# A change to a kernel

A Trainium2 kernel in raw Bass. Each change is traced through the code before it is run; then its result is given, and at the end why.

## The inputs

From the reference program:

~~~python
kernel_name = 'mk_perceiver_d4_seqx_r8_a6d029'
~~~

The reference program's inputs, by name, type and shape:

~~~text
x: float32 [32, 32, 128]
ctx_1024: float32 [32, 257, 128]
fside_Bx16xSxS2_0: float32 [32, 16, 32, 257]
mask_BxS2_bk1: bool [32, 257]
L0_xattn_Wk: float32 [128, 128]
L0_xattn_Wv: float32 [128, 128]
L0_xattn_bv: float32 [128]
L0_xattn_Wq: float32 [128, 128]
L0_xattn_bq: float32 [128]
L0_xattn_Wo: float32 [128, 128]
L0_xattn_bo: float32 [128]
L0_attn_Wq: float32 [128, 128]
L0_attn_Wk: float32 [128, 128]
L0_attn_Wv: float32 [128, 128]
L0_attn_Wg: float32 [128, 128]
L0_attn_Wo: float32 [128, 128]
L0_attn_gamma: float32 [128]
L0_attn_beta: float32 [128]
L0_ffn_Wg: float32 [128, 8]
L0_ffn_Ws1: float32 [128, 256]
L0_ffn_Ws3: float32 [128, 256]
L0_ffn_Ws2: float32 [256, 128]
L0_ffn_We1: float32 [8, 128, 256]
L0_ffn_We3: float32 [8, 128, 256]
L0_ffn_We2: float32 [8, 256, 128]
L1_xattn_Wq: float32 [128, 1024]
L1_xattn_Wkv: float32 [128, 2048]
L1_xattn_Wo: float32 [1024, 128]
L1_xattn_bo: float32 [128]
L1_attn_wq: float32 [128, 128]
L1_attn_wk: float32 [32, 128]
L1_attn_wv: float32 [32, 128]
L1_attn_wo: float32 [128, 128]
L1_ffn_gate_w: float32 [128, 4]
L1_ffn_gate_b: float32 [4]
L1_ffn_dp_w1: float32 [128, 64]
L1_ffn_dp_b1: float32 [64]
L1_ffn_dp_w2: float32 [64, 1]
L1_ffn_dp_b2: float32 [1]
L1_ffn_ew1: float32 [4, 128, 256]
L1_ffn_eb1: float32 [4, 256]
L1_ffn_ew2: float32 [4, 256, 128]
L1_ffn_eb2: float32 [4, 128]
L2_xattn_Wq: float32 [128, 128]
L2_xattn_Wk: float32 [128, 128]
L2_xattn_Wv: float32 [128, 128]
L2_xattn_Wo: float32 [128, 128]
L2_xattn_W1: float32 [512, 128]
L2_xattn_b1: float32 [512]
L2_xattn_W2: float32 [128, 512]
L2_xattn_b2: float32 [128]
L2_xattn_g1: float32 [128]
L2_xattn_be1: float32 [128]
L2_xattn_g2: float32 [128]
L2_xattn_be2: float32 [128]
L2_attn_Wq: float32 [128, 128]
L2_attn_bq: float32 [128]
L2_attn_Wk: float32 [128, 128]
L2_attn_bk: float32 [128]
L2_attn_Wv: float32 [128, 128]
L2_attn_bv: float32 [128]
L2_attn_Wo: float32 [128, 128]
L2_attn_bo: float32 [128]
L2_attn_rel_bias: float32 [32, 16]
L2_attn_W1: float32 [128, 128]
L2_attn_b1: float32 [128]
L2_attn_W2: float32 [128, 128]
L2_attn_b2: float32 [128]
L2_ffn_Wg: float32 [4, 128, 4]
L2_ffn_bg: float32 [4, 4]
L2_ffn_W1: float32 [4, 128, 512]
L2_ffn_b1: float32 [4, 512]
L2_ffn_W2: float32 [4, 512, 128]
L2_ffn_b2: float32 [4, 128]
L3_xattn_Wq: float32 [128, 128]
L3_xattn_bq: float32 [128]
L3_xattn_Wk: float32 [128, 128]
L3_xattn_bk: float32 [128]
L3_xattn_Wv: float32 [128, 128]
L3_xattn_bv: float32 [128]
L3_xattn_Wo: float32 [128, 128]
L3_xattn_bo: float32 [128]
L3_attn_W_qkv: float32 [384, 128]
L3_attn_W_proj: float32 [128, 128]
L3_attn_b_proj: float32 [128]
L3_attn_ln_gamma: float32 [128]
L3_attn_ln_beta: float32 [128]
L3_attn_spatial_centers: float32 [128, 2]
L3_ffn_U1: float32 [128, 32]
L3_ffn_V1: float32 [32, 512]
L3_ffn_b1: float32 [512]
L3_ffn_U2: float32 [512, 32]
L3_ffn_V2: float32 [32, 128]
L3_ffn_b2: float32 [128]
~~~

## The kernel

This version passes the check below. Parts that the changes do not touch are left out, as marked.

~~~python
from contextlib import ExitStack
import concourse.bass as bass
from concourse import mybir
F32 = mybir.dt.float32
I32 = mybir.dt.int32
ALU = mybir.AluOpType
ACT = mybir.ActivationFunctionType
AX = mybir.AxisListType.X
P = 128
B = 32
S = 32
NT = B * S // P
TOK = B * S
KEYS = 257
KPAD = 260
H = 16
HG = 4
DK = 8
FQ = P + 1
DH1 = 64
UNIT = 256
# ... lines 22 to 27 stand in the diff
    groups = {
# ... lines 29 to 66 left out
    def up(self, name, k=1):
        self.n[name] = self.n.get(name, 0) + k
        return self.value(name)
# ... lines 70 to 83 left out
def perceiver(nc, ctxT, ctxN, fside, mask, wpack, wrows, l1x_w, units, relb, x_in, out):
    ctx = ExitStack()
    with ctx:
        def sb(name, shape, dt=F32):
# ... lines 88 to 95 left out
        ZT = sb("ZT", [P, TOK])
        OT = sb("OT", [P, TOK])
        ACC = sb("ACC", [P, NT, P])
        ACCB = sb("ACCB", [P, NT, P])
        CTX = sb("CTX", [P, 2, 2592])
        WB = sb("WB", [P, 2, WCOLS])
# ... lines 102 to 104 left out
        SM = sb("SM", [P, 1456])
# ... lines 106 to 111 stand in the diff
        def w(name):
            a, n = SPANS[name]
            return W[:, a:a + n]
        def row(name):
            return RB[:, ROWS.index(name), :]
        def rows_t(name, nt=NT):
            return row(name).unsqueeze(1).broadcast_to([P, nt, P])
        def flat_rows(name):
            return row(name).unsqueeze(1).broadcast_to([P, NT, P])
        def col(name, n=1):
            a = SPANS["cols"][0] + COLS[name]
            return W[:, a:a + n]
        def ar(a, n):
            return AR[:, a:a + n]
# ... lines 126 to 128 left out
        names = """act_ran dve_ran pool_ran
# ... lines 130 to 147 left out
            ck_ready ck_taken ck_taken_d ck_taken_p cq_ready cq_taken  cv_ready cv_taken c_vb_ready
# ... lines 149 to 155 stand in the diff
        l0_at = lambda s: CTX[:, s % 6, 0:l0_size] if s % 6 < 2 else ar(7172 + l0_size * (s % 6 - 2), l0_size)
# ... lines 157 to 159 left out
        l0_qp = ar(0, TOK)
        l0_qt = ar(TOK, TOK)
        l0_p = [ar(2048 + KEYS * k, KEYS) for k in range(4)]
# ... lines 163 to 199 left out
        x_u = ar(10004, 96).rearrange("p (h n) -> p h n", h=3)
# ... lines 201 to 206 stand in the diff
        c_last = SM[0:32, 924:1052]
# ... lines 208 to 212 left out
        c_q = ar(0, TOK)
# ... lines 214 to 223 left out
        c_rt = ACCB[:, 0:4, :].rearrange("p t n -> p (t n)")
# ... lines 225 to 227 left out
        r_by_bucket = ACCB[:, 0, :].rearrange("p (m k) -> p m k", m=4)
# ... lines 229 to 242 stand in the diff
        tile_of = lambda a: lambda t: a[:, t, :]
# ... lines 244 to 246 left out
        f_pt = ar(3072, TOK)
# ... lines 248 to 264 left out
        def _(sp):
            seen = Tally(sp)
            sp.dma_start(X[:, :, :], x_in).then_inc(sig["x_landed"], 16)
            a, cols = SPANS["group_first"]
            sp.dma_start(W[:, a:a + cols], wpack[:, a:a + cols]).then_inc(sig["w_first"], 16)
            sp.dma_start(c_last, ctxN[:, 2 * P:KEYS, 0:P].rearrange("b j f -> b (j f)"))\
                .then_inc(sig["last_landed"], 16)
            def load_units(layer, trips=1):
                u0, nu = FF_UNITS[layer]
                if seen.n.get("down_ready"):
                    sp.wait_ge(sig["down_ready"], seen.up("down_ready", 0))
                def load(u, q, free):
                    if free:
                        sp.wait_ge(sig["down_ready"], seen.up("down_ready", 2))
# ... lines 279 to 303 left out
            def l0_load(s):
                if s >= 6:
                    sp.wait_ge(sig["l0s_u"], s - 5)
                if s >= L0_TURNED:
                    src = ctxT[4 * s:4 * s + 4, :, :].rearrange("j p k -> p j k")
                    sp.dma_start(l0_cT[s], src).then_inc(sig[f"keys_landed{s - L0_TURNED}"], 16)
                src = ctxN[4 * s:4 * s + 4, 0:2 * P, :].rearrange("j (p c) f -> p j (c f)", c=2)
                sp.dma_start(l0_cn[s].rearrange("p j c f -> p j (c f)"), src)                    .then_inc(sig[f"l0_rows_landed{s % 6}"], 16)
            for s in range(L0X_STEPS):
                l0_load(s)
            sp.wait_ge(sig["w_l0"], 16)
            load_units("l0f")
            def l1_load(b, k, free):
                if free:
                    sp.wait_ge(sig["yu_ready"], seen.up("yu_ready"))
                    sp.wait_ge(sig["yl_ready"], seen.up("yl_ready"))
                d = sig[f"ctx_landed{k}"]
                sp.dma_start(c_T[k], ctxT[bass.ds(b, 1), :, :].rearrange("j p k -> (j p) k")).then_inc(d, 16)
                src = ctxN[bass.ds(b, 1), 0:2 * P, :].rearrange("j (c p) f -> (j p) c f", c=2)
                sp.dma_start(c_N[k], src).then_inc(d, 16)
                src = ctxN[bass.ds(b, 1), 2 * P:KEYS, :].rearrange("j p f -> (j p) f").broadcast_to([P, FQ])
                sp.dma_start(y_last[k], src).then_inc(d, 16)
# ... lines 326 to 328 left out
            sp.wait_ge(sig["l0s_u"], L0X_STEPS)
# ... lines 330 to 333 left out
            def x_load(b, k, free, with_bias):
                if free:
                    sp.wait_ge(sig["xmax"], seen.up("xmax", 2))
                    sp.wait_ge(sig["xs_ready"], seen.up("xs_ready", 2))
                d = sig[f"ctx_landed{k}"]
                sp.dma_start(c_T[k], ctxT[bass.ds(b, 1), :, :].rearrange("j p k -> (j p) k")).then_inc(d, 16)
                if with_bias:
                    src = fside[bass.ds(b, 1), :, :].rearrange("j (g p) k -> (j p) g k", g=HG)
                    sp.dma_start(c_F[k], src).then_inc(d, 16)
# ... lines 343 to 349 left out
            sp.wait_ge(sig["yu_ready"], seen.up("yu_ready", 0))
            x_loads(True)
            load_units("l2x")
            def kv_load(b0, n, name):
                slot = kv_slot(b0)
                dst = CTX[:, :, :].rearrange("p a n -> p (a n)")[:, KPAD * slot:KPAD * (slot + n)]
                sp.dma_start(dst.rearrange("p (j k) -> p j k", j=n), ctxT[b0:b0 + n, :, :].rearrange("j p k -> p j k"))\
                    .then_inc(sig[name], 16)
            sp.wait_ge(sig["xmax"], seen.up("xmax", 0))
# ... lines 359 to 370 stand in the diff
                sp.dma_start(*to_tokens(u)).then_inc(sig["pair_out_landed"], 16)
            load_units("l2f")
            sp.wait_ge(sig["kv_ready"], 48)
            for b in range(LIVE):
                x_load(b, b % 4, b >= 4, False)
            load_units("l3f")
            sp.wait_ge(sig["w_l3"], 16)
            u0, v2 = FF_UNITS["l3f"][0], SPANS["l3f_v2"][0]
            for c in range(4):
                r = slice(32 * c, 32 * c + 32)
                src = units[u0 + c // 2:u0 + c // 2 + 1, 0:32, P * (c % 2):P * (c % 2) + P]
                sp.dma_start(V1R[r, :], src.rearrange("u p n -> (u p) n")).then_inc(sig["rank_landed"], 16)
                if c:
                    sp.dma_start(W[r, v2:v2 + P], wpack[0:32, v2:v2 + P]).then_inc(sig["rank_landed"], 16)
            for a, b, ready, k in ((0, 4, "out_d", 1), (4, 6, "out_a", 1), (6, 8, "out_d", 2)):
                sp.wait_ge(sig[ready], k)
                sp.dma_start(out[:, a:b, :], X[:, a:b, :]).then_inc(sig["out_landed"], 16)
            sp.wait_ge(sig["out_landed"], 48)
        @block.tensor
        def _(pe):
            seen = Tally(pe)
            bank = lambda k: PS[:, k, :]
# ... lines 393 to 402 left out
            def keep_clock(k, times, cols=512):
                for _ in range(times):
                    pe.matmul(PS[:, k, 0:cols], ident, W[:, 0:cols], start=True, stop=True, skip_group_check=True)
            def half_taken(hh):
                name = ("turned_a", "turned_d")[hh]
                pe.wait_ge(sig[name], seen.up(name))
# ... lines 409 to 420 left out
            def project(src, weight, halves=None):
                for t in range(NT):
                    if halves and t % 4 == 0:
                        halves(t // 4)
                    m = pe.matmul(PS[:, 6 + t // 4, 128 * (t % 4):128 * (t % 4) + 128],
                                  src[:, P * t:P * t + P], weight, start=False, stop=True, skip_group_check=True)
                    if t % 4 == 3:
                        m.then_inc(sig["proj_ready"], 1)
# ... lines 429 to 431 left out
                def up(q, hh, first=False):
                    if hh == 0:
                        pe.wait_ge(sig[f"unit_landed{q}"], seen.up(f"unit_landed{q}", 16))
                    for c in range(2):
                        if not first:
                            pe.wait_ge(sig["h_ready"], seen.up("h_ready"))
                        m = pe.matmul(bank(2 * c), WB[:, q, 128 * c:128 * c + 128],
                                      src[:, 512 * hh:512 * hh + 512], start=True, stop=True)
                        if gated:
                            m = pe.matmul(bank(2 * c + 1), WB[:, q, UNIT + 128 * c:UNIT + 128 * c + 128],
                                          src[:, 512 * hh:512 * hh + 512], start=True, stop=True)
                        m.then_inc(sig["up_ready"], 1)
# ... lines 444 to 735 left out
            def taken(*names):
                for name in names:
                    pe.wait_ge(sig[name], seen.up(name))
# ... lines 739 to 747 left out
            def c_scores(half, groups, query, causal=False):
                for tt in range(4):
                    for b in range(4):
                        for g in groups:
                            r = slice(32 * g, 32 * g + 32)
                            n = 16 * half + 4 * tt + b
                            m = pe.matmul(c_out_at(half, b, g)[:, P * tt:P * tt + P], query(n)[r],
                                          c_kb[r, P * n:P * n + P], start=not causal, stop=True,
# ... lines 756 to 762 stand in the diff
                    m = pe.transpose(PS[:, u if to is None else to, P * tt:P * tt + P], c_p[u][:, P * tt:P * tt + P],
# ... lines 764 to 773 left out
            def c_weigh(u):
# ... lines 775 to 786 left out
                if u % 4 == 2:
                    m.then_inc(sig["c_values"], 1)
# ... lines 789 to 809 left out
            def self_attention(q, k, v, o, wrote, causal, bias=None):
# ... lines 811 to 818 left out
                def keys(bank_k, part):
# ... lines 820 to 858 left out
                if bias:
                    pe.wait_ge(sig["bias_ready"], bias)
# ... lines 861 to 872 left out
            def kv_project(b, k):
                pe.matmul(PS[:, k, 0:KEYS], w("l3x_k"), kv_T[kv_slot(b)][:, 0:KEYS], start=True, stop=True)\
                    .then_inc(sig["kv_ready"], 1)
                for c in range(2):
                    m = pe.matmul(PS[:, k + 1, P * c:P * c + P], kv_T[kv_slot(b)][:, P * c:P * c + P], w("l3x_v"),
                                  start=True, stop=True)
                m.then_inc(sig["kv_ready"], 1)
# ... lines 880 to 918 stand in the diff
                c_turn(0)
# ... lines 920 to 960 left out
            def cross(kname, vname, biased, src, bias=None):
# ... lines 962 to 1038 left out
                def x_stored(b):
                    q = b % 2
                    keys = kv_k(b) if b >= LIVE else None
# ... lines 1042 to 1056 left out
                if biased:
                    x_four(first=True)
                    seen.loop(B // 4 - 2, {f"ctx_landed{k}": 32 for k in range(4)} |
                              {"xmax": 8, "xexp": 16, "xsum_spread": 8, "xt_ready": 12} |
                              {k: 4 for k in "xk_taken xv_taken xqb xpt_a xpt_d".split()}, lambda i: x_four())
                    x_four(last=True)
                    x_turn(1, 0, last=True)
                    x_turn(1, 1, last=True)
# ... lines 1065 to 1072 stand in the diff
                    x_turn(1, 1, last=True)
                    x_pv(2, values=kv_v(B - 2))
                    x_pv(3, values=kv_v(B - 1))
                seen.up("xt_ready", 3)
                seen.up("xmax", 2 if biased else 2 * B)
                if bias:
                    pe.wait_ge(sig["bias_ready"], bias)
# ... lines 1080 to 1094 left out
            wide(2, w("l2a_q"), XNT, True).then_inc(sig["lin_ready"], 1)
            wide(4, w("l2a_k"), XNT).then_inc(sig["lin_ready"], 1)
            wide(6, w("l2a_v"), XNT).then_inc(sig["lin_ready"], 1)
            pair_attention()
            pe.wait_ge(sig["c_pt_taken"], 16)
            pe.wait_ge(sig["sum_ready"], 1)
# ... lines 1101 to 1122 stand in the diff
                turn(XN) if r == 0 else turn(ACC, "down_used")
                src = XNT if r == 0 else ZT
                def gates():
                    for t in range(NT):
                        m = pe.matmul(PS[:, 6, 4 * t:4 * t + 4], src[:, P * t:P * t + P],
# ... lines 1128 to 1133 stand in the diff
            pe.wait_ge(sig["w_l3"], 16)
# ... lines 1135 to 1137 left out
            project(OT, w("l3x_o"))
            keep_clock(2, 1)
            self_attention("l3a_q", "l3a_k", 1, "l3a_o", 5, False, 10)
            turn(XN)
            for hh in range(2):
                half_taken(hh)
                pe.matmul(bank(2 + hh), VW[:, 3, :], XNT[:, 512 * hh:512 * hh + 512], start=True, stop=True)\
                    .then_inc(sig["lin_ready"], 1)
# ... lines 1146 to 1156 left out
            pe.wait_ge(sig["rank_landed"], 16 * 7)
# ... lines 1158 to 1197 left out
        def _(act):
            seen = Tally(act)
            def f(o, i, fn=ACT.Identity, **k):
                return act.activation(o, i, fn, **k)
# ... lines 1202 to 1232 left out
            def ff(layer, gates=None, between=None):
                gated, fn, _ = LAYERS_FF[layer]
                nu = FF_UNITS[layer][1]
                def half(q, hh, landed=False):
# ... lines 1237 to 1244 left out
                    for c in range(2):
# ... lines 1246 to 1248 left out
                        f(f_h[hh][:, c, :], PS[:, 2 * c, :], fn,
                                 bias=WB[:, q, 3 * UNIT + c:3 * UNIT + c + 1]).then_inc(sig["h_ready"], 1)
# ... lines 1251 to 1437 left out
            def c_weighed(half):
                act.wait_ge(sig["c_values"], seen.up("c_values"))
                act.copy(c_un[half], PS[:, 4 * half, :]).then_inc(sig["c_un_taken"], 1)
                act.wait_ge(sig["c_un_taken"], seen.up("c_un_taken"))
            def self_attention(scale, second_norm=False):
                norm(carried_tile, XN)
                turned(XNT[:, :])
                if second_norm:
                    act.wait_ge(sig["second_var"], 1)
                    f(second, second, ACT.Sqrt, bias=eps_col).then_inc(sig["second_std"], 1)
# ... lines 1448 to 1451 left out
                for half in range(2):
# ... lines 1453 to 1457 left out
                    f(c_q[:, 512 * half:512 * half + 512], PS[:, 4, :], scale=scale).then_inc(sig["cq_taken"], 1)
# ... lines 1459 to 1462 left out
                for hh, name in enumerate(("x_half_a", "x_half_d")):
                    act.copy(flat(X)[:, 512 * hh:512 * hh + 512], PS[:, 6 + hh, :]).then_inc(sig[name], 1)
# ... lines 1465 to 1493 left out
            def entropy():
                act.wait_ge(sig["gate_entropy"], seen.up("gate_entropy"))
                f(g_z[:, 2, :], g_z[:, 1, :], ACT.Exp, scale=-1.0).then_inc(sig["gate_act"], 1)
                act.wait_ge(sig["gate_act"], seen.up("gate_act"))
# ... lines 1498 to 1506 stand in the diff
                    act.wait_ge(sig["xk_ready"], seen.up("xk_ready"))
                    f(x_k[k % 2], PS[:, 0, 0:KEYS], bias=col(bk) if bk else 0.0).then_inc(sig["xk_taken"], 1)
# ... lines 1509 to 1559 left out
            turned(ZT[:, :], LAYERS_FF["l2x"][1], scale=z_scale, bias=z_shift)
# ... lines 1561 to 1564 left out
            act.wait_ge(sig["lin_ready"], seen.up("lin_ready"))
# ... lines 1566 to 1590 stand in the diff
                name = "ck_taken" if h else "act_ran"
# ... lines 1592 to 1603 left out
            act.wait_ge(sig["c_out"], 4)
# ... lines 1605 to 1619 stand in the diff
                f(g_e[:, 0:32], g_e[:, 0:32], ACT.Exp).then_inc(sig["gate_act"], 1)
                act.wait_ge(sig["gate_act"], seen.up("gate_act"))
                prepare(LAYERS_FF["l2f"][1])
            for r in range(4):
                turned(XNT[:, :] if r == 0 else ZT[:, :], LAYERS_FF["l2f"][1])
# ... lines 1625 to 1631 left out
            act.wait_ge(sig["lin_ready"], seen.up("lin_ready"))
            seen.up("lin_ready")
            act.copy(f_pt[:, 0:512], PS[:, 2, :]).then_inc(sig["lin_taken"], 1)
            act.wait_ge(sig["lin_taken"], seen.up("lin_taken"))
            for hh in range(2):
                for c in range(4):
                    act.wait_ge(sig["up_ready"], seen.up("up_ready"))
                    f(r_h[hh][c], PS[:, r_up[hh][c], :], LAYERS_FF["l3f"][1],
                      bias=WB[:, c // 2, 3 * UNIT + c % 2:3 * UNIT + c % 2 + 1]).then_inc(sig["h_ready"], 1)
                    act.wait_ge(sig["h_ready"], seen.up("h_ready"))
            act.wait_ge(sig["down_ready"], seen.up("down_ready", 2))
            act.copy(ZT[:, 512:768], PS[:, 5, 0:256]).then_inc(sig["turned_a"], 1)
            act.wait_ge(sig["turned_a"], seen.up("turned_a"))
            act.wait_ge(sig["proj_ready"], 2 * 9 + 2)
            act.copy(flat(X)[:, 512:768], PS[:, 7, 0:256]).then_inc(sig["out_a"], 1)
            act.wait_ge(sig["out_a"], 1)
        @block.vector
        def _(dve):
            seen = Tally(dve)
            def tt(o, a, b, op):
                return dve.tensor_tensor(o, a, b, op)
# ... lines 1653 to 1725 left out
                dve.tensor_reduce(g_m, rk, AX, ALU.add).then_inc(sig["dve_ran"], 1)
# ... lines 1727 to 1735 left out
                dve.tensor_reduce(g_m, gl, AX, ALU.max).then_inc(sig["dve_ran"], 1)
# ... lines 1737 to 1739 left out
            def ff(layer, into=ACC, middle=None):
                gated, _, weighed = LAYERS_FF[layer]
                u0, nu = FF_UNITS[layer]
                def hidden(hh):
# ... lines 1744 to 1895 left out
                dve.tensor_scalar(lq[:, t4, :], PS[:, b4, 0:256], 0.0, None, ALU.max).then_inc(sig["dve_ran"], 1)
# ... lines 1897 to 1907 left out
            dve.tensor_reduce(r1, qk.rearrange("p (m d) -> p m d", d=DK), AX, ALU.add).then_inc(sig["dve_ran"], 1)
# ... lines 1909 to 1913 left out
            dve.tensor_reduce(r2, qs.rearrange("p (m d) -> p m d", d=DK), AX, ALU.add).then_inc(sig["dve_ran"], 1)
            dve.wait_ge(sig["dve_ran"], seen.up("dve_ran"))
            dve.tensor_scalar(r2, r2, 1e-6, None, ALU.add).then_inc(sig["dve_ran"], 1)
# ... lines 1917 to 1939 left out
            dve.tensor_copy(g_l, g_e).then_inc(sig["dve_ran"], 1)
            dve.wait_ge(sig["dve_ran"], seen.up("dve_ran"))
            rank_gates(8, w("rank_low8"))
            dve.tensor_scalar(g_rank, g_rank, 2.0, None, ALU.is_lt).then_inc(sig["dve_ran"], 1)
# ... lines 1944 to 1946 left out
                dve.tensor_scalar(f_w[:, :, 0:8], f_w[:, :, 0:8], 1.0 / 3.0, None, ALU.mult).then_inc(sig["dve_ran"], 1)
# ... lines 1948 to 1955 left out
            dve.tensor_scalar(y_hi, MK[:, :, :], 10.0, -5.0, ALU.mult, ALU.add).then_inc(sig["dve_ran"], 1)
# ... lines 1957 to 2015 left out
                dve.tensor_reduce(c_max[u], src, AX, ALU.max).then_inc(sig["dve_ran"], 1)
# ... lines 2017 to 2043 left out
            def c_values(k, halves=(0, 1)):
                for half in halves:
                    dve.wait_ge(sig["cv_ready"], seen.up("cv_ready"))
                    dve.transpose(c_vc[:, 512 * half:512 * half + 512], PS[:, k + half, :]).then_inc(sig["cv_taken"], 1)
                    dve.wait_ge(sig["cv_taken"], seen.up("cv_taken"))
            def attend(pairs=False, then=None):
                if not pairs:
# ... lines 2051 to 2058 left out
                    c_values(2)
                    seen.up("x_half_d")
                    if then:
                        then()
# ... lines 2063 to 2069 stand in the diff
                c_sums(7)
                c_close(1, pairs)
# ... lines 2072 to 2090 left out
            dve.tensor_scalar(z(1), z(0), -1.0, None, ALU.mult).then_inc(sig["dve_ran"], 1)
# ... lines 2092 to 2094 left out
            dve.tensor_scalar(z(0), z(0), 0.0, None, ALU.max).then_inc(sig["dve_ran"], 1)
# ... lines 2096 to 2099 left out
            dve.tensor_scalar(z(0), z(0), 0.5, 1.0 / 1.5, ALU.subtract, ALU.mult).then_inc(sig["dve_ran"], 1)
            dve.wait_ge(sig["dve_ran"], seen.up("dve_ran"))
            dve.tensor_scalar(z(0), z(0), 0.0, 1.0, ALU.max, ALU.min).then_inc(sig["dve_ran"], 1)
            dve.wait_ge(sig["dve_ran"], seen.up("dve_ran"))
            dve.tensor_scalar(z(0), z(0), 3.0, 1.0, ALU.mult, ALU.add).then_inc(sig["dve_ran"], 1)
            dve.wait_ge(sig["dve_ran"], seen.up("dve_ran"))
            dve.tensor_scalar(z(1), z(0), 1.5, 1.0, ALU.is_ge, ALU.add).then_inc(sig["dve_ran"], 1)
            dve.wait_ge(sig["dve_ran"], seen.up("dve_ran"))
            dve.tensor_scalar(z(4), z(0), 2.5, None, ALU.is_gt).then_inc(sig["dve_ran"], 1)
# ... lines 2109 to 2111 left out
            dve.tensor_scalar(z(4), z(0), 3.5, None, ALU.is_ge).then_inc(sig["dve_ran"], 1)
# ... lines 2113 to 2116 left out
            tt(rk, rk, z(1).unsqueeze(2).broadcast_to([P, NT, 4]), ALU.is_lt).then_inc(sig["dve_ran"], 1)
# ... lines 2118 to 2130 left out
            def cross(biased, bv):
                dve.wait_ge(sig["last_ready"], seen.up("last_ready"))
                if biased:
                    dve.tensor_copy(z_scale, PS[:, 7, P:P + 1]).then_inc(sig["dve_ran"], 1)
                    dve.tensor_copy(z_shift, PS[:, 7, 2 * P:2 * P + 1]).then_inc(sig["dve_ran"], 1)
# ... lines 2136 to 2220 left out
                if bv:
                    dve.tensor_scalar(OT[:, :], OT[:, :], col(bv), None, ALU.add).then_inc(sig["x_out"], 1)
# ... lines 2223 to 2232 left out
            tt(flat(ACC), PSF[:, 3072:4096], flat_rows("l2x_b2"), ALU.add).then_inc(sig["acc_ready"], 1)
# ... lines 2234 to 2247 left out
            stats(tile_of(X), range(4, NT))
# ... lines 2249 to 2269 stand in the diff
            seen.up("dve_ran")
            for h in (2, 3):
                name = "ck_taken_d" if h == 3 else "dve_ran"
# ... lines 2273 to 2291 stand in the diff
                if hh == 0:
# ... lines 2293 to 2302 left out
            dve.tensor_copy(flat(ACC), flat(XN)).then_inc(sig["dve_ran"], 1)
# ... lines 2304 to 2314 left out
                dve.tensor_scalar(g_rank[:, 0:32], g_rank[:, 0:32], 2.0, None, ALU.is_lt).then_inc(sig["dve_ran"], 1)
# ... lines 2316 to 2336 left out
                dve.wait_ge(sig["second_root"], 1)
# ... lines 2338 to 2344 stand in the diff
            dve.tensor_copy(ZT[:, 0:512], PS[:, 4, :]).then_inc(sig["down_used"], 1)
# ... lines 2346 to 2349 left out
            dve.tensor_copy(ZT[:, 768:1024], PS[:, 4, 0:256]).then_inc(sig["down_used"], 1)
# ... lines 2351 to 2355 left out
        def _(pool):
# ... lines 2357 to 2364 left out
            def bias(name):
# ... lines 2366 to 2375 left out
            for g in ("l0", "l1", "l2", "l3"):
                a, cols = SPANS["group_" + g]
                if g == "l1":
                    pool.dma_start(RB[:, 1:, :], wrows[:, 1:, :].rearrange("a r n -> (a) r n")
                                   .broadcast_to([P, len(ROWS) - 1, P])).then_inc(sig["rows_landed"], 16)
# ... lines 2381 to 2385 left out
            for j in range(4):
                pool.dma_start(r_raw[32 * j:32 * j + 32], relb.broadcast_to([32, 512])).then_inc(sig["relb_landed"], 16)
# ... lines 2388 to 2539 left out
            bias("l2x_be2")
# ... lines 2541 to 2543 left out
            pool.wait_ge(sig["z_scaled"], 1)
# ... lines 2545 to 2560 stand in the diff
                pool.tensor_scalar(keys[:, :, h], of, w("mask4")[:, h:h + 1], None, ALU.mult)\
                    .then_inc(sig["ck_taken_p" if h == 3 else "pool_ran"], 1)
                if h < 3:
                    seen.up("pool_ran")
            pool.wait_ge(sig["ck_taken_p"], 1)
# ... lines 2566 to 2572 stand in the diff
                    pool.wait_ge(sig["turned"], 2 * 16)
                    pool.tensor_tensor(X[:, :, :], X[:, :, :], ACC[:, :, :], ALU.add).then_inc(sig["sum_ready"], 1)
# ... lines 2575 to 2577 left out
            bias("l3x_bo")
            spread(True)
            normed(16)
            pool.tensor_tensor(x_shift, row("l3a_lnb"), row("l3a_bp"), ALU.add).then_inc(sig["pool_ran"], 1)
# ... lines 2582 to 2600 left out
def kernel(**inputs):
# ... lines 2602 to 2608 left out
    def put(name, m):
        at, n = SPANS[name]
        m = np.asarray(m)
        wp[:m.shape[0], at:at + m.shape[1]] = m
# ... lines 2613 to 2634 left out
    put("l1f_gate", a["L1_ffn_gate_w"])
    put("l1f_dp1", a["L1_ffn_dp_w1"])
    put("l1f_dp2", a["L1_ffn_dp_w2"])
    for c in "qkvo":
        put("l2x_" + c, a["L2_xattn_W" + c].T)
        put("l3x_" + c, a["L3_xattn_W" + c].T)
    by_feature = np.arange(P).reshape(16, 8).T.reshape(-1)
# ... lines 2642 to 2648 stand in the diff
    put("onehot", np.tile(one_hot_buckets().reshape(32, 1024), (4, 1)))
    put("l2f_gate", np.concatenate(list(a["L2_ffn_Wg"]), 1))
    for i, c in enumerate("qkv"):
        put("l3a_" + c, a["L3_attn_W_qkv"][128 * i:128 * i + 128].T)
    put("l3a_o", a["L3_attn_W_proj"].T)
    put("l3f_u1", a["L3_ffn_U1"])
    put("l3f_v2", a["L3_ffn_V2"])
# ... lines 2656 to 2745 left out
~~~

## The check

Each version is built for the chip and then run in the instruction-level simulator with its race detector on. The run must end, and the outputs must be finite and agree with the reference within bounds. A version can fail by a data race, a semaphore race, a deadlock, NaN or inf, wrong values, a read of memory that it has not written, or a refusal by the build. The simulator fills memory that was never written with NaN and refuses most reads of bytes that still belong to an earlier tile.

## Change 1, to the kernel above

~~~diff
--- before.py
+++ after.py
@@ -22,6 +22,7 @@
 WCOLS = 3 * UNIT + 2
 LN_EPS = 1e-5
 LIVE = 8
+KV_EARLY = 8
 KV = 513
 L0X_STEPS = B // 4
 def weight_plan():
@@ -106,6 +107,8 @@
         AR = sb("AR", [P, 24624])
         MK = sb("MK", [P, 3, B], I32)
         VW = sb("VW", [P, 4, P])
+        dram = nc.dram_tensor("pair_dram", (3, P, TOK), F32, kind="Internal").ap()
+        pair_dram = [dram[k] for k in range(3)]
         V1R = sb("V1R", [P, P])
         PS = ctx.enter_context(nc.psum_tensor("PS", [P, 8, 512], F32))
         PSF = PS[:, :, :].rearrange("p b n -> p (b n)")
@@ -149,7 +152,7 @@
             c_scores c_shift c_exp c_rec c_turned c_pt_taken c_values c_un_taken c_spread c_rec_turned c_rec_taken c_select c_out
             second_var second_std second_root
             kv_ready kv_taken kv_taken_a
-            pair_staged pair_staged_d pair_v pair_q pair_landed pair_out_landed pair_pool bias_turned bias_taken_r rank_landed""".split()
+            pair_staged pair_staged_d pair_sent pair_sent_k pair_landed pair_v pair_out_landed pair_out_pool bias_turned rank_landed""".split()
         sig = {n: ctx.enter_context(nc.semaphore(n)) for n in names}
         block = ctx.enter_context(nc.Block())
         l0_size = 4 * KPAD + 8 * FQ
@@ -201,6 +204,11 @@
         x_at = lambda g: 256 * (g % 2) + P * (g // 2)
         x_bank = lambda g: 2 + 2 * (g % 2) + g // 2
         kv_T = [CTX[:, :, :].rearrange("p a n -> p (a n)")[:, KPAD * j:KPAD * j + KPAD] for j in range(19)]
+        kv_order = [20 + n for n in range(12)] + [LIVE + n for n in range(12)]
+        kv_bank = lambda m: 2 * (m % 3) if m < 12 else 2 + 2 * (m % 2)
+        def kv_counts(m):
+            d = 2 * KV_EARLY + (2 * (m + 1) if m < 6 else 12 + min(m - 5, 6))
+            return d, 0 if m < 6 else m - 5 if m < 12 else 6 + 2 * (m - 11)
         kv_slot = lambda b: b - 20 if b >= 20 else b + 4 if b < 15 else b - 15
         kv_k = lambda b: ar(12312 + KV * (b - LIVE), KEYS)
         kv_v = lambda b: ar(12312 + KV * (b - LIVE) + KEYS, 256).rearrange("p (c n) -> p c n", c=2)
@@ -229,14 +237,15 @@
         r_small = ACCB[:, 1, 0:32]
         second = SM[:, 728:736]
         x_shift = Y[:, 0, :]
-        c_v = ar(17408, TOK)
-        c_tokens = ar(2048, 3072)
-        c_pairs = ar(14336, 3072)
-        staged = lambda k: c_tokens.rearrange("p (u k x) -> p k u x", u=H, k=3)[:, k]
-        pair_part = lambda k: c_pairs.rearrange("p (c k m) -> p k m c", c=H, k=3)[:, k]
-        def to_pairs(u):
-            return (c_pairs[DK * u:DK * u + DK, :].rearrange("i (c y) -> i c y", c=H),
-                    c_tokens[:, 192 * u:192 * u + 192])
+        c_wide = ar(1024, P)
+        c_tokens = [ar(a, TOK) for a in (2048, 3072, 6144)]
+        c_pairs = [ar(14336 + TOK * k, TOK) for k in range(3)]
+        pair_part = lambda k: c_pairs[k].rearrange("p (c m) -> p m c", c=H)
+        def sent(k):
+            return (pair_dram[k].rearrange("(u i) (c x) -> (i c) u x", u=H, c=H),
+                    c_tokens[k].rearrange("p (u x) -> p u x", u=H))
+        def to_pairs(k):
+            return c_pairs[k], pair_dram[k]
         def to_tokens(u):
             return ZT[:, 64 * u:64 * u + 64], OT[DK * u:DK * u + DK, :].rearrange("i (c x) -> i c x", c=H)
         flat = lambda a: a[:, :, :].rearrange("p t n -> p (t n)")
@@ -359,12 +368,21 @@
             sp.wait_ge(sig["xs_ready"], seen.up("xs_ready", 0))
             kv_load(20, 12, "keys_landed0")
             kv_load(8, 7, "keys_landed1")
+            sp.wait_ge(sig["pair_staged"], 1)
+            sp.dma_start(*sent(0)).then_inc(sig["pair_sent"], 16)
+            sp.wait_ge(sig["pair_staged_d"], 1)
+            sp.dma_start(*sent(1)).then_inc(sig["pair_sent_k"], 16)
+            sp.wait_ge(sig["pair_sent"], 16)
+            sp.dma_start(*to_pairs(0)).then_inc(sig["pair_landed"], 16)
             sp.wait_ge(sig["pair_staged"], 2)
-            sp.wait_ge(sig["pair_staged_d"], 1)
-            for u in (8, 9, 10, 11, 12, 13):
-                sp.dma_start(*to_pairs(u)).then_inc(sig["pair_landed"], 16)
-            sp.wait_ge(sig["pair_landed"], 16 * 11)
-            sp.wait_ge(sig["kv_ready"], 24)
+            sp.dma_start(*sent(2)).then_inc(sig["pair_sent"], 16)
+            sp.wait_ge(sig["pair_sent_k"], 16)
+            sp.dma_start(*to_pairs(1)).then_inc(sig["pair_landed"], 16)
+            sp.wait_ge(sig["pair_sent"], 32)
+            sp.dma_start(*to_pairs(2)).then_inc(sig["pair_v"], 16)
+            sp.wait_ge(sig["pair_landed"], 32)
+            sp.wait_ge(sig["pair_v"], 16)
+            sp.wait_ge(sig["kv_ready"], 2 * KV_EARLY)
             kv_load(15, 5, "keys_landed2")
             sp.wait_ge(sig["c_out"], seen.up("c_out", 4))
             for u in range(6, 11):
@@ -756,7 +774,8 @@
                                           skip_group_check=True)
                 m.then_inc(sig["c_scores"], len(groups))
             def c_values(k, v, source):
-                pe.matmul(bank(k), VW[:, v, :], source, start=True, stop=True).then_inc(sig["cv_ready"], 1)
+                to = bank(k).rearrange("p (m c) -> p m c", c=H) if len(source.shape) == 3 else bank(k)
+                pe.matmul(to, VW[:, v, :], source, start=True, stop=True).then_inc(sig["cv_ready"], 1)
             def c_turn(u, to=None):
                 pe.wait_ge(sig["c_exp"], seen.up("c_exp"))
                 for tt in range(4):
@@ -880,39 +899,43 @@
             def kv_early():
                 pe.wait_ge(sig["w_l3"], 16)
                 pe.wait_ge(sig["keys_landed0"], 32)
-                for n in range(12):
+                for n in range(KV_EARLY):
                     if n == 0:
                         pe.wait_ge(sig["pair_staged"], 1)
                     elif n == 1:
                         pe.wait_ge(sig["pair_staged_d"], 1)
+                        pe.matmul(PS[:, 1, 0:P], w("l2a_w1"), w("l2a_w2"), start=True, stop=True)
+                        pe.matmul(PS[:, 1, P:2 * P], c_wide, w("l2a_w2"), start=True, stop=True)\
+                            .then_inc(sig["lin_ready"], 1)
                     else:
                         pe.wait_ge(sig["kv_taken"], 2 * n - 2)
-                    kv_project(20 + n, 2 + 2 * (n % 2))
-            def kv_late():
-                pe.wait_ge(sig["keys_landed1"], 32)
-                pe.wait_ge(sig["keys_landed2"], 32)
-                for n in range(12):
-                    if 3 <= n < 9:
-                        pe.wait_ge(sig["kv_taken"], 24 + 2 * (n - 2))
-                    elif n >= 9:
-                        pe.wait_ge(sig["kv_taken"], 36 + n - 8)
-                        pe.wait_ge(sig["kv_taken_a"], n - 8)
-                    kv_project(8 + n, 2 * (n % 3))
+                    kv_project(kv_order[n], 2 + 2 * (n % 2))
+            def kv_late(first, last):
+                if first == 0:
+                    pe.wait_ge(sig["keys_landed1"], 32)
+                for m in range(first, last):
+                    if kv_order[KV_EARLY + m] == 15:
+                        pe.wait_ge(sig["keys_landed2"], 32)
+                    if m >= 3:
+                        d, a = kv_counts(m - 3 if m < 12 else m - 2)
+                        pe.wait_ge(sig["kv_taken"], d)
+                        if a:
+                            pe.wait_ge(sig["kv_taken_a"], a)
+                    kv_project(kv_order[KV_EARLY + m], kv_bank(m))
             def pair_attention():
                 query = lambda n: c_q[:, 32 * n:32 * n + 32]
                 for tt in range(4):
                     m = pe.transpose(PS[:, 0, P * tt:P * tt + P], r_table[:, P * tt:P * tt + P], ident)
                 m.then_inc(sig["bias_turned"], 1)
                 kv_early()
-                pe.wait_ge(sig["pair_v"], 1)
-                c_values(6, 2, c_v[:, 0:512])
-                taken("ck_taken", "ck_taken_d", "bias_taken_r")
-                pe.wait_ge(sig["kv_taken"], 24)
+                taken("ck_taken", "ck_taken_d")
+                pe.wait_ge(sig["kv_taken"], 2 * KV_EARLY)
                 c_scores(0, (0, 1), query)
                 c_scores(0, (2, 3), query)
-                pe.wait_ge(sig["pair_v"], 2)
-                c_values(7, 2, c_v[:, 512:1024])
-                taken("ck_taken", "ck_taken_p", "pair_q")
+                pe.wait_ge(sig["pair_v"], 16)
+                for half in range(2):
+                    c_values(6 + half, 2, pair_part(2)[:, 32 * half:32 * half + 32, :])
+                taken("ck_taken", "ck_taken_p")
                 c_scores(1, (0, 1), query)
                 taken("cv_taken", "cv_taken")
                 c_scores(1, (2, 3), query)
@@ -1065,8 +1088,6 @@
                     x_pv(2)
                     x_pv(3, last=True)
                 else:
-                    pe.wait_ge(sig["kv_taken"], 24 + 18)
-                    pe.wait_ge(sig["kv_taken_a"], 6)
                     for b in range(B):
                         x_stored(b)
                     x_turn(1, 0, last=True)
@@ -1101,22 +1122,19 @@
             carry(ACC)
             out_taken(0)
             out_taken(1)
-            kv_late()
+            kv_late(0, 10)
             pe.wait_ge(sig["pair_out_landed"], 16 * 11)
-            pe.wait_ge(sig["pair_pool"], 16 * (5 + H - 11))
+            pe.wait_ge(sig["pair_out_pool"], 16 * (H - 11))
             project(ZT, w("l2a_o"))
+            kv_late(10, 12)
             turn(Z)
-            for hh in range(2):
-                half_taken(hh)
-                pe.matmul(bank(2 + hh), w("l2a_w1"), ZT[:, 512 * hh:512 * hh + 512], start=True, stop=True)\
-                    .then_inc(sig["lin_ready"], 1)
             pe.wait_ge(sig["acc_ready"], 2)
             carry(ACC)
+            project(ZT, w("l2a_w1"), half_taken)
+            kv_late(12, 16)
             def hidden(hh):
                 name = ("lin_taken", "lin_taken_d")[hh]
                 pe.wait_ge(sig[name], seen.up(name))
-            project(OT, w("l2a_w2"), hidden)
-            keep_clock(4, 6)
             seen.up("norm_act", 4)
             seen.up("norm_ready", 4)
             def moe_round(r):
@@ -1128,6 +1146,8 @@
                                       w("l2f_gate")[:, 4 * r:4 * r + 4], start=True, stop=True)
                     m.then_inc(sig["gate_mm"], 1)
                 ff("l2f", src, gates, close=r == 3)
+            pe.wait_ge(sig["kv_taken"], kv_counts(15)[0])
+            pe.wait_ge(sig["kv_taken_a"], kv_counts(15)[1])
             for r in range(4):
                 moe_round(r)
             keep_clock(2, 2)
@@ -1498,9 +1518,13 @@
                 f(g_z[:, 3, :], g_z[:, 2, :], ACT.Ln, bias=SM[:, 500:501]).then_inc(sig["gate_act"], 1)
                 act.wait_ge(sig["gate_act"], seen.up("gate_act"))
             ff("l1f", between=entropy)
-            def kv_take(n):
-                act.wait_ge(sig["kv_ready"], 24 + 2 * n + 2)
-                act.copy(kv_v(8 + n), PS[:, 2 * (n % 3) + 1, 0:256].rearrange("p (c n) -> p c n", c=2))\
+            def kv_take(m, keys=False):
+                n = KV_EARLY + m
+                if keys:
+                    act.wait_ge(sig["kv_ready"], 2 * n + 1)
+                    f(kv_k(kv_order[n]), PS[:, kv_bank(m), 0:KEYS], bias=col("l3x_bk")).then_inc(sig["kv_taken_a"], 1)
+                act.wait_ge(sig["kv_ready"], 2 * n + 2)
+                act.copy(kv_v(kv_order[n]), PS[:, kv_bank(m) + 1, 0:256].rearrange("p (c n) -> p c n", c=2))\
                     .then_inc(sig["kv_taken_a"], 1)
             def cross(bk):
                 def x_keys(k):
@@ -1566,25 +1590,22 @@
             for k in (0, 2):
                 if k:
                     act.wait_ge(sig["lin_ready"], seen.up("lin_ready", 2))
-                f(staged(k), PSF[:, TOK + TOK * k:2 * TOK + TOK * k].rearrange("p (u x) -> p u x", u=H),
-                  bias=col("l2a_b" + "qkv"[k])).then_inc(sig["pair_staged"], 1)
+                f(c_tokens[k], PSF[:, TOK + TOK * k:2 * TOK + TOK * k], bias=col("l2a_b" + "qkv"[k]))\
+                    .then_inc(sig["pair_staged"], 1)
                 act.wait_ge(sig["pair_staged"], seen.up("pair_staged"))
-            act.wait_ge(sig["pair_staged_d"], 1)
-            for u in (0, 1, 2, 3, 4):
-                act.dma_start(*to_pairs(u)).then_inc(sig["pair_landed"], 16)
             act.wait_ge(sig["bias_turned"], 1)
-            act.copy(c_rt, PS[:, 0, :]).then_inc(sig["bias_taken_r"], 1)
-            act.wait_ge(sig["bias_taken_r"], 1)
-            act.wait_ge(sig["pair_landed"], 16 * 11)
-            act.wait_ge(sig["pair_pool"], 16 * 5)
+            act.copy(c_rt, PS[:, 0, :]).then_inc(sig["act_ran"], 1)
+            act.wait_ge(sig["act_ran"], seen.up("act_ran"))
+            seen.up("lin_ready")
+            act.wait_ge(sig["pair_landed"], 32)
             dst = c_kb[:, 0:2048].rearrange("p (n h m c) -> p h n m c", n=16, h=4, m=2)
             of = pair_part(1)[:, 0:32, :].rearrange("p (n m) c -> p n m c", m=2)
             for h in (0, 1):
                 name = "ck_taken" if h else "act_ran"
                 f(dst[:, h], of, scale=w("mask4")[:, h:h + 1]).then_inc(sig[name], 1)
                 act.wait_ge(sig[name], seen.up(name))
-            act.copy(c_q[:, 512:1024].rearrange("p (m c) -> p m c", c=H), pair_part(0)[:, 32:64, :])                .then_inc(sig["pair_q"], 1)
-            act.wait_ge(sig["pair_q"], 1)
+            act.copy(c_q[:, 512:1024].rearrange("p (m c) -> p m c", c=H), pair_part(0)[:, 32:64, :])                .then_inc(sig["act_ran"], 1)
+            act.wait_ge(sig["act_ran"], seen.up("act_ran"))
             dst = c_kb[:, 2048:4096].rearrange("p (n h m c) -> p h n m c", n=16, h=4, m=2)
             of = pair_part(1)[:, 32:64, :].rearrange("p (n m) c -> p n m c", m=2)
             for h in (0, 1):
@@ -1605,15 +1626,15 @@
             for u in range(0, 6):
                 act.dma_start(*to_tokens(u)).then_inc(sig["pair_out_landed"], 16)
             prepare(ACT.Sqrt)
-            for n in range(6, 12):
-                kv_take(n)
+            for m in range(6, 10):
+                kv_take(m)
             norm(carried_tile, Z, 0.0)
+            for m in range(10, 12):
+                kv_take(m)
             turned(ZT[:, :])
-            act.wait_ge(sig["lin_ready"], seen.up("lin_ready"))
-            seen.up("lin_ready")
-            f(OT[:, 0:512], PS[:, 2, :], bias=col("l2a_b1")).then_inc(sig["lin_taken"], 1)
-            act.wait_ge(sig["lin_taken"], seen.up("lin_taken"))
             norm(carried_tile, Y, 0.0)
+            for m in range(12, 16):
+                kv_take(m, True)
             norm(tile_of(X), XN)
             def gate_exp():
                 act.wait_ge(sig["gate_shift"], seen.up("gate_shift"))
@@ -2063,7 +2084,7 @@
                 for u in range(8):
                     c_shift(u)
                     if pairs and u == 0:
-                        c_values(6, (1,))
+                        c_values(6)
                     if u:
                         c_sums(u - 1)
                 c_close(0, pairs)
@@ -2249,21 +2270,28 @@
             moments(1)
             second_tiles(tile_of(X), XN)
             turned(XNT[:, :])
+            dve.tensor_copy(c_wide, col("l2a_b1").broadcast_to([P, P])).then_inc(sig["dve_ran"], 1)
+            dve.wait_ge(sig["dve_ran"], seen.up("dve_ran"))
             dve.wait_ge(sig["lin_ready"], 6 + 2)
-            dve.tensor_scalar(staged(1), PSF[:, 2048:3072].rearrange("p (u x) -> p u x", u=H), col("l2a_bk"), None,
-                              ALU.add).then_inc(sig["pair_staged_d"], 1)
+            dve.tensor_scalar(c_tokens[1], PSF[:, 2048:3072], col("l2a_bk"), None, ALU.add)\
+                .then_inc(sig["pair_staged_d"], 1)
             dve.wait_ge(sig["pair_staged_d"], 1)
-            def kv_take(b, n, k, values=True):
+            def kv_take(n, k, values=True):
+                b = kv_order[n]
                 dve.wait_ge(sig["kv_ready"], 2 * n + 1)
                 dve.tensor_scalar(kv_k(b), PS[:, k, 0:KEYS], col("l3x_bk"), None, ALU.add).then_inc(sig["kv_taken"], 1)
                 if values:
                     dve.wait_ge(sig["kv_ready"], 2 * n + 2)
                     dve.tensor_copy(kv_v(b), PS[:, k + 1, 0:256].rearrange("p (c n) -> p c n", c=2))\
                         .then_inc(sig["kv_taken"], 1)
-            for n in range(12):
-                kv_take(20 + n, n, 2 + 2 * (n % 2))
-            dve.wait_ge(sig["pair_landed"], 16 * 11)
-            dve.wait_ge(sig["pair_pool"], 16 * 5)
+            for n in range(KV_EARLY):
+                kv_take(n, 2 + 2 * (n % 2))
+            dve.wait_ge(sig["lin_ready"], 6 + 4)
+            dve.tensor_copy(w("l2a_w1"), PS[:, 1, 0:P]).then_inc(sig["dve_ran"], 1)
+            seen.up("dve_ran")
+            tt(row("l2a_b2"), row("l2a_b2"), PS[:, 1, P:2 * P], ALU.add).then_inc(sig["dve_ran"], 1)
+            seen.up("dve_ran")
+            dve.wait_ge(sig["pair_landed"], 32)
             dst = c_kb[:, 0:2048].rearrange("p (n h m c) -> p h n m c", n=16, h=4, m=2)
             of = pair_part(1)[:, 0:32, :].rearrange("p (n m) c -> p n m c", m=2)
             dve.tensor_copy(c_q[:, 0:512].rearrange("p (m c) -> p m c", c=H), pair_part(0)[:, 0:32, :])                .then_inc(sig["dve_ran"], 1)
@@ -2273,19 +2301,16 @@
                 dve.tensor_scalar(dst[:, h], of, w("mask4")[:, h:h + 1], None, ALU.mult)\
                     .then_inc(sig[name], 1)
                 dve.wait_ge(sig[name], seen.up(name))
-            c_values(6, (0,))
             attend(True)
-            for n in range(12):
-                kv_take(8 + n, 12 + n, 2 * (n % 3), n < 6)
+            for m in range(10):
+                kv_take(KV_EARLY + m, kv_bank(m), m < 6)
             layernorm(carried_tile, Z, True)
+            for m in range(10, 12):
+                kv_take(KV_EARLY + m, kv_bank(m), False)
             turned(ZT[:, :])
             dve.wait_ge(sig["norm_act"], 4 * 12)
             tt(ACC[:, :, :], Z[:, :, :], rows_t("l2a_b2"), ALU.add).then_inc(sig["acc_ready"], 1)
             dve.wait_ge(sig["acc_ready"], seen.up("acc_ready"))
-            dve.wait_ge(sig["lin_ready"], 6 + 3 + 2)
-            dve.tensor_scalar(OT[:, 512:1024], PS[:, 3, :], col("l2a_b1"), None, ALU.add)\
-                .then_inc(sig["lin_taken_d"], 1)
-            dve.wait_ge(sig["lin_taken_d"], seen.up("lin_taken_d"))
             layernorm(carried_tile, Y, True)
             for hh in range(2):
                 s = slice(512 * hh, 512 * hh + 512)
@@ -2338,7 +2363,7 @@
             attend(then=second_root)
             layernorm(carried_tile, XN, True)
             turned(XNT[:, :], True)
-            dve.wait_ge(sig["lin_ready"], 6 + 3 + 2 + 2)
+            dve.wait_ge(sig["lin_ready"], 6 + 4 + 2)
             dve.tensor_copy(f_pt[:, 512:1024], PS[:, 3, :]).then_inc(sig["lin_taken_d"], 1)
             dve.wait_ge(sig["lin_taken_d"], seen.up("lin_taken_d"))
             dve.wait_ge(sig["down_ready"], seen.up("down_ready"))
@@ -2545,16 +2570,7 @@
             normed(11)
             pool.tensor_tensor(ACC[:, :, :], XN[:, :, :], rows_t("l2a_bo"), ALU.add).then_inc(sig["sum_ready"], 1)
             pool.wait_ge(sig["sum_ready"], 1)
-            pool.wait_ge(sig["pair_staged"], 2)
-            pool.wait_ge(sig["pair_staged_d"], 1)
-            for u in (6, 7, 5, 14, 15):
-                pool.dma_start(*to_pairs(u)).then_inc(sig["pair_pool"], 16)
-            pool.wait_ge(sig["pair_landed"], 16 * 11)
-            pool.wait_ge(sig["pair_pool"], 16 * 5)
-            for half in range(2):
-                pool.tensor_copy(c_v[:, 512 * half:512 * half + 512].rearrange("p (m c) -> p m c", c=H),
-                                 pair_part(2)[:, 32 * half:32 * half + 32, :]).then_inc(sig["pair_v"], 1)
-            pool.wait_ge(sig["pair_v"], 2)
+            pool.wait_ge(sig["pair_landed"], 32)
             keys = c_kb[:, 2048:4096].rearrange("p (n h m c) -> p n h m c", n=16, h=4, m=2)
             of = pair_part(1)[:, 32:64, :].rearrange("p (n m) c -> p n m c", m=2)
             for h in (2, 3):
@@ -2566,7 +2582,7 @@
             spread_values()
             pool.wait_ge(sig["c_out"], seen.up("c_out", 2))
             for u in range(11, H):
-                pool.dma_start(*to_tokens(u)).then_inc(sig["pair_pool"], 16)
+                pool.dma_start(*to_tokens(u)).then_inc(sig["pair_out_pool"], 16)
             normed(14)
             for r in range(4):
                 if r == 3:
@@ -2642,7 +2658,7 @@
     for c in "qkv":
         put("l2a_" + c, a["L2_attn_W" + c].T[:, by_feature])
     put("l2a_o", a["L2_attn_Wo"].T[by_feature])
-    put("l2a_w1", a["L2_attn_W1"].T)
+    put("l2a_w1", a["L2_attn_W1"])
     put("l2a_w2", a["L2_attn_W2"].T)
     put("head_mask", (p[:, None] // 32 == (p[None, :] % 32) // 8).astype(f))
     put("fold", (p[:, None] % 32 == np.arange(32)[None, :]).astype(f))
~~~

### Trace

1. Inventory, in diff order.
- `KV_EARLY = 8` replaces 12 early projections.
- `pair_dram`, a DRAM scratch of shape (3, 128, 1024).
- Semaphore names: `pair_sent`, `pair_sent_k`, `pair_out_pool` added; `pair_q`, `pair_pool`, `bias_taken_r` dropped.
- `kv_order`, `kv_bank`, `kv_counts`.
- `c_wide` at AR 1024; `c_tokens` at 2048, 3072, 6144; `c_pairs` at 14336 + 1024k; `sent`, `to_pairs`.
- SP: six whole-tensor DMAs replace the per-`u` ones.
- PE: 3-D `c_values`, weight fold in bank 1, split `kv_late`, one projection instead of two.
- ACT: `kv_take` with keys, 2-D staging, `act_ran` for two copies.
- DVE: `c_values(6)` moves behind `c_shift(0)`, fold copies, `kv_take` by order.
- Pool: DMAs and `c_v` copies removed.
- Host: `l2a_w1` no longer transposed.

2. Is the fold the same arithmetic? Before: hidden = W1·Zᵀ + b1, then out = hiddenᵀ·W2ᵀ. A matmul gives lhsT.T @ rhs. With `l2a_w1` = W1, `matmul(PS[:, 1, 0:P], w("l2a_w1"), w("l2a_w2"))` gives W1ᵀW2ᵀ, which is what `project(ZT, w("l2a_w1"), half_taken)` needs. `c_wide` holds b1[p] in every column, so the second product has b1·W2ᵀ in every row, and the DVE adds it to `row("l2a_b2")`. The old step was an Identity with bias, so nothing nonlinear is lost. The values agree.

3. Fold ordering. DVE writes `c_wide`, waits on `dve_ran`, then raises `pair_staged_d`; PE waits for that at n == 1. The second fold matmul raises `lin_ready` to 10 (6 + 3 + 1), and DVE waits 6 + 4 before copying over `l2a_w1`, so PE has finished reading it. Both matmuls share bank 1 with start=True; the Trainium skill's PSUM page says such a start clears bits and not data, and neither accumulates, so both halves survive. Two fold copies call `seen.up("dve_ran")` without a wait; the h = 2 wait uses the summed count, so it needs them all. `ck_taken_d` follows, and PE takes it before `c_scores`, so bank 1 is not overwritten under a read. The tensor_tensor has only one PSUM input. Closed.

4. `lin_ready` later. ACT reaches 9 at k = 2; the added `seen.up("lin_ready")` makes 10; its l3f wait is 11 and a further up makes 12. PE issues 10 + 2 = 12, and DVE waits 6 + 4 + 2 = 12. The `lin_taken` pair loses one increment and each engine's Tally loses one up. Consistent.

5. Pair DMAs. `sent(k)`: "(u i) (c x) -> (i c) u x" with u 16, i 8, c 16, x 64. Step of i is 1024 and of c is 64, and 16·64 = 1024, so (i c) merges into 128 rows of step 64. The source is [128, 16, 64], matching shapes. Row (u i), column (c x) returns as `c_pairs[k]`, and "p (c m) -> p m c" keeps the old partition u·8 + i. In `sent(k)` each DRAM run is 64 floats. No partition is stepped in a later dim on the SBUF side.

6. Their waits. `pair_sent` reaches 16 from `sent(0)` alone, since `sent(2)` is issued after that wait; the next wait is 32. `sent(1)` has its own semaphore. `pair_landed` is only waited at its full 32, and `pair_v` at 16. The skill's DMA page says only the full count means data landed, and every DRAM read-back follows a full count. No partial-count wait.

7. Do token buffers get overwritten while still being sent? `c_kb` is written after `pair_landed` 32, which implies `sent(0)` and `sent(1)` finished; `sent(2)` reads AR 6144..7167. A writer there that follows `pair_v` is ordered after it. `c_shift(0)` runs before the `cv_ready` wait, so a `c_p[0]` at 6144 would not be ordered through it. The addresses of `c_kb`, `c_p`, `c_vc` and the spread values are left out. A buffer filled from the values would be ordered through `pair_v` and `cv_ready`. The printed lines show no overlap; the doubt stays as a risk.

8. `c_values` shapes. Source `pair_part(2)[:, 32 * half:32 * half + 32, :]` is [128, 32, 16]; the output is bank 6 or 7 viewed as [128, 32, 16], 512 columns in one bank. The V projection in banks 6 and 7 was taken by ACT before `sent(2)`. DVE now takes both halves after `c_shift(0)`. PE does `c_scores(0)` first, which `c_shift(0)` needs, then `c_values`; later it waits twice for `cv_taken`. There is no cycle.

9. Dropped `bias_taken_r` and `pair_q`. ACT waits on `act_ran` for the `c_rt` copy before raising the first `ck_taken`, and for the `c_q` copy before the second. PE takes those in the same places. Bank 0 and both halves of `c_q` remain ordered.

10. Early kv. n = 0..7 cover b = 20..27; n = 7 waits for `kv_taken` 12, the takes of n = 5, which used the same bank pair. SP loads b = 15..19 into slots 0..4 after `kv_ready` 16, when those slots are read. AR for b = 20..27 is 18468..22571, above `c_pairs`, which ends at 17408.

11. Late kv. m = 0..3 are b = 28..31 in slots 8..11, untouched by reloads; m = 4..10 are b = 8..14; m = 11 is b = 15, where `keys_landed2` is waited for. Banks: m = 3 is bank 0 and waits counts(0) = 18; m = 9 waits counts(6) = (29, 1); m = 12 is bank 2 and waits counts(10) = (33, 5), m = 10 being bank 2; m = 14 waits counts(12) = (34, 8), bank 2. DVE gives 16 + 12 + 6 = 34, and ACT 6 + 8 = 14, which is counts(15).

12. Could the split deadlock? PE does m = 0..9 before `project`; DVE takes all ten and ACT takes 6..9 before their norms. m = 10, 11 need counts(7) and (8), already given. m = 12, 13 need the takes of 10, 11, which precede `turned`. ACT takes 12..15 before the norm feeding the next turn. `kv_ready` ends at 48, as SP requires. No cycle.

13. Could `turn(Z)` overwrite m = 10 or 11, in banks 2 to 5, before the takes after the norm? The body of `turn` is left out. The m ≥ 12 formula also keeps off banks 0 and 1, consistent with transposes there; m = 9, in bank 0, is taken before either norm finishes. The added `kv_taken` waits before the MoE rounds protect banks 2 to 5 from `ff`.

14. Output semaphores: the pool's five `to_tokens` give 80, and PE waits 16·(16 − 11) = 80; the other eleven give 176. Both match.

15. Weighing: no printed line gives a fault. The riskiest new access is the `sent(2)` read of AR 6144..7167; `sp.wait_ge(sig["pair_sent"], 32)` and the PE wait on `pair_v` order it against writers downstream of the values. Second is the `turn(Z)` bank use. The forecast is a pass, with a data race as the main alternative.

Verdict before the run: it passes the check (chance of passing: 70 in 100).

### Result

The version passed the check.

## Why change 1 passed

A near version failed with a data race:

~~~text
PsumBankConflict: PSUM bank conflict (core 0): DVE READ(PS) and the earlier Activation READ(PS) both use PSUM bank 1, partitions 0-31, and nothing orders them: the earlier instruction is Activation instruction #542 and engine DVE is only synchronized with Activation instructions through #539.
Prior Instruction I-6707 : ACT TensorCopy wait:S[lin_ready]>=10 out=[dt.float32@W_set+3505:[[6081, 128], [1, 128]]] in=[dt.float32@PS_set+512:[[4096, 128], [1, 128]]]  update:S[act_ran]++1
[cut]
~~~

From that version to this one:

~~~diff
--- before.py
+++ after.py
@@ -1597,7 +1597,5 @@
             act.copy(c_rt, PS[:, 0, :]).then_inc(sig["act_ran"], 1)
             act.wait_ge(sig["act_ran"], seen.up("act_ran"))
-            act.wait_ge(sig["lin_ready"], seen.up("lin_ready"))
-            act.copy(w("l2a_w1"), PS[:, 1, 0:P]).then_inc(sig["act_ran"], 1)
-            act.wait_ge(sig["act_ran"], seen.up("act_ran"))
+            seen.up("lin_ready")
             act.wait_ge(sig["pair_landed"], 32)
             dst = c_kb[:, 0:2048].rearrange("p (n h m c) -> p h n m c", n=16, h=4, m=2)
@@ -2290,4 +2288,6 @@
                 kv_take(n, 2 + 2 * (n % 2))
             dve.wait_ge(sig["lin_ready"], 6 + 4)
+            dve.tensor_copy(w("l2a_w1"), PS[:, 1, 0:P]).then_inc(sig["dve_ran"], 1)
+            seen.up("dve_ran")
             tt(row("l2a_b2"), row("l2a_b2"), PS[:, 1, P:2 * P], ALU.add).then_inc(sig["dve_ran"], 1)
             seen.up("dve_ran")
~~~

The easiest break is the folded weight in PSUM bank 1. PE writes `PS[:, 1, 0:P]` and `PS[:, 1, P:2 * P]`, then raises `lin_ready` to 10; both halves must be read out of one bank.

In the near version ACT copied the first half into `w("l2a_w1")`, while DVE read bank 1 after the same count. Each waited for PE, and neither for the other. The message names the ACT copy (wait `lin_ready>=10`, PS offset 512, which is bank 1) and a DVE read of bank 1; DVE was synchronized only through ACT #539, and the copy is #542. The DVE instruction is not named; likely it is `tt(row("l2a_b2"), ...)`. Disjoint columns do not help: the message states the conflict for two reads, and the Trainium skill's PSUM page says the same of two engines on one bank and quadrant.

Here `dve.tensor_copy(w("l2a_w1"), PS[:, 1, 0:P])` puts both reads on DVE, and ACT keeps only `seen.up("lin_ready")` for its count. Before its first `c_scores` PE takes `ck_taken_d`, which DVE raises after waiting for a `dve_ran` count that includes both fold reads. The pass settles nothing about the chip.

The trace in hindsight. The forecast was right. The recounts agree: `lin_ready` 10 then 12, `kv_taken` 34, `kv_taken_a` 14, `kv_ready` 48, output semaphores 80 and 176.

The deciding place is step 3, and it closes only part of it: PE's writes against the later readers, and the overwrite of `l2a_w1`. It never asks whether ACT also reads bank 1, the fault the near version shows, though the printed ACT lines answer it.

Steps 7 and 13 rested on left-out lines (addresses of `c_kb` and `c_p`, the body of `turn`). The pass settles both doubts for the simulated run: no race was reported on the `sent(2)` read or on banks 2 to 5.

To carry over. When a change puts two results in one PSUM bank, list every engine that reads that bank and check that the readers are ordered with each other, not only with the matmul; disjoint columns and read against read do not excuse them.
